# A change to a kernel

A Trainium2 kernel in Tile for eight cores. Each change is traced through the code before it is run; then its result is given, and at the end why.

## The kernel

This version passes the check below.

~~~python
import contextlib
import concourse.bass as bass
from concourse import mybir
from concourse.libnrt import PhysicalAddress, get_dma_mask_from_physical, logical_to_physical_core_id
from concourse.masks import make_identity
F32 = mybir.dt.float32
BF = mybir.dt.bfloat16
ALU = mybir.AluOpType
AF = mybir.ActivationFunctionType
AX = mybir.AxisListType
ET = mybir.EngineType
EPS = 1e-5
def input_shard_spec():
    return {"L0_attn_x": (("core_a", "core_b"), "hbm", None)}
def route(arm, rank, src=None):
    base = arm.logical - arm.logical % 8
    phys = lambda r: logical_to_physical_core_id(base + r, arm.node_id_4, trn_type="TRN2")
    pd = phys(rank)
    pa = PhysicalAddress.from_phys(pd, node_id=arm.node_id_4)
    mask = get_dma_mask_from_physical(int(arm) % 128 if src is None else phys(src), pd)
    return dict(pid=pa.pnc, routing_id=pa.rid, dma_engine_mask=mask)
def arrivals(arm, rank, srcs):
    return sum(bin(route(arm, rank, r)["dma_engine_mask"]).count("1") for r in srcs)
def kernel(tc, ins, outs):
    nc = tc.nc
    with contextlib.ExitStack() as st:
        body(tc, nc, ins, outs[0], st)
def body(tc, nc, ins, out, st):
    V, S, P, T, Y = nc.vector, nc.scalar, nc.gpsimd, nc.tensor, nc.sync
    x = ins["L0_attn_x"][:, :, :].flatten_outer_dims()
    cp = st.enter_context(tc.sbuf_pool(name="const", bufs=1))
    wk = st.enter_context(tc.sbuf_pool(name="work", bufs=8))
    pt = st.enter_context(tc.psum_pool(name="pt", bufs=2))
    pm = st.enter_context(tc.psum_pool(name="pm", bufs=4))
    pf = st.enter_context(tc.psum_pool(name="pf", bufs=2))
    dp = st.enter_context(tc.tile_pool(name="dram", bufs=1, space=bass.MemoryType.DRAM))
    st.enter_context(tc.manual_schedule(engines={ET.PE, ET.Activation, ET.DVE, ET.Pool, ET.SP}))
    def sb(shape, name, dt=F32):
        return cp.tile(shape, dt, name=name)
    stp = [sb([128, 1], f"stp{d}") for d in range(2)]
    hal = sb([128, 2], "hal", BF)
    rec = sb([128, 8, 4, 256], "rec", BF)
    P.memset(hal[:], 0.0)
    cc = st.enter_context(tc.collective(replica_groups=[list(range(8))], shared_outs=[stp[0][:], stp[1][:], hal[:], rec[:]], sems=8))
    wn = [sb([128, 2, 256], f"wn{i}", BF) for i in range(4)]
    vec = sb([128, 7, 2], "vec", BF)
    rwn = sb([8, 256], "rwn", BF)
    xt = [sb([128, 2, 256], f"xt{h}", BF) for h in range(2)]
    xj = lambda j: xt[j // 2][:, j % 2, :]
    cb = sb([128, 8], "cb", BF)
    sg, su = sb([128, 2, 128], "sg", BF), sb([128, 2, 128], "su", BF)
    wg, wu = sb([128, 8, 2, 128], "wg", BF), sb([128, 8, 2, 128], "wu", BF)
    sd, wd = sb([128, 256], "sd", BF), sb([128, 8, 256], "wd", BF)
    def ldw(i, nm, q=Y):
        q.dma_start(out=wn[i][:], in_=ins["L0_attn_" + nm][:, :].rearrange("(p k) c -> p k c", k=2))
    def ldv(i, nm):
        Y.dma_start(out=vec[:, i, :], in_=ins["L0_attn_" + nm][:].rearrange("(p k) -> p k", k=2))
    xv = x.rearrange("(h j p) c -> h p j c", h=2, j=2)
    for h in range(2):
        Y.dma_start(out=xt[h][:], in_=xv[h])
    Y.dma_start(out=rwn[:], in_=ins["L0_ffn_router_weight"][:, :])
    ldw(0, "Wk")
    ldv(0, "time_mix_k")
    ldv(1, "ln_w")
    ldv(2, "ln_b")
    ldw(2, "Wr")
    ldv(3, "time_mix_r")
    ldv(5, "time_decay")
    ldv(6, "time_first")
    Y.dma_start(out=cb[:], in_=ins["L0_ffn_correction_bias"][:].unsqueeze(0).broadcast_to([128, 8]))
    ldv(4, "time_mix_v")
    junk = sb([128, 512], "junk", BF)
    V.memset(junk[:], 0.0)
    ident = sb([128, 128], "ident", BF)
    make_identity(nc, ident[:])
    ones = sb([128, 128], "ones", BF)
    P.memset(ones[:], 1.0)
    ldw(1, "Wv", P)
    ldw(3, "Wo", P)
    P.dma_start(out=wg[:], in_=ins["L0_ffn_w_gate"][:, :, :].rearrange("e (p k) i -> p e k i", k=2))
    P.dma_start(out=wu[:], in_=ins["L0_ffn_w_up"][:, :, :].rearrange("e (p k) i -> p e k i", k=2))
    P.dma_start(out=sg[:], in_=ins["L0_ffn_sw_gate"][:, :].rearrange("(p k) i -> p k i", k=2))
    P.dma_start(out=su[:], in_=ins["L0_ffn_sw_up"][:, :].rearrange("(p k) i -> p k i", k=2))
    even = nc.vector.partition_id() % 2 == 0
    dmy = sb([128, 1], "dmy")
    S.activation(dmy[:], junk[:, 0:1], AF.Sqrt)
    warm = pm.tile([128, 512], F32, name="mm")
    def heat(n):
        for _ in range(n):
            T.matmul(warm[:], junk[:, 0:128], junk[:], start=True, stop=True)
    vf = sb([128, 2, 2], "vf")
    mx = [sb([128, 2, 2], f"mx{i}") for i in range(3)]
    mxv = sb([128, 2], "mxv")
    ww = {i: sb([128, 2, 2, 256], f"ww{i}", BF) for i in (0, 2)}
    wv = sb([128, 2, 256], "wv", BF)
    wo = sb([128, 2, 256], "wo", BF)
    vslot = {0: 0, 2: 3}
    def wT(i, ps):
        for k in range(2):
            for r in range(2):
                T.transpose(ps[:, k, r * 128:(r + 1) * 128], wn[i][:, r, k::2], ident[:])
    def wev(i, ps, ks):
        for k in ks:
            for w in range(2):
                S.activation(ww[i][:, w, k, :], ps[:, k, :], AF.Identity, scale=mx[i][:, w, k:k + 1])
    def mixv(i):
        V.tensor_copy(mx[i][:, 0, :], vec[:, vslot[i], :])
        V.tensor_scalar(mx[i][:, 1, :], vec[:, vslot[i], :], -1.0, 1.0, ALU.mult, ALU.add)
    bst = sb([128, 4, 6], "bst")
    mv = sb([128, 4, 2], "mv")
    va = sb([128, 2, 4], "va")
    rs = sb([128, 2, 4], "rs")
    xn = sb([128, 4, 256], "xn", BF)
    xr = sb([128, 4, 256], "xr", BF)
    xT = sb([128, 2, 512], "xT", BF)
    rwT = sb([128, 2, 8], "rwT", BF)
    heat(5)
    rps = pf.tile([128, 2, 8], BF, name="ffn")
    for h in range(2):
        xps = pt.tile([128, 2, 256], BF, name="tp")
        for j in range(2):
            for k in range(2):
                T.transpose(xps[:, k, j * 128:(j + 1) * 128], xj(2 * h + j)[:, k::2], ident[:])
        S.copy(xT[:, :, h * 256:(h + 1) * 256], xps[:])
    for k in range(2):
        T.transpose(rps[:, k, :], rwn[:, k::2], ident[0:8, 0:8])
    heat(2)
    for j in range(4):
        V.bn_stats(bst[:, j, :], xj(j))
        if j:
            V.bn_aggr(mv[:, j - 1, :], bst[:, j - 1, :])
    V.bn_aggr(mv[:, 3, :], bst[:, 3, :])
    V.tensor_scalar(va[:, 0, :], mv[:, :, 1], EPS, None, ALU.add)
    V.tensor_scalar(va[:, 1, :], mv[:, :, 1], 1.0 + EPS, EPS * EPS, ALU.mult, ALU.add)
    V.tensor_copy(rwT[:], rps[:])
    mixv(0)
    S.activation(va[:], va[:], AF.Sqrt)
    S.activation(dmy[:], junk[:, 0:1], AF.Silu)
    lg = pf.tile([128, 5, 8], F32, name="ffn")
    for k in range(2):
        T.matmul(lg[:, 4, :], ones[:], rwT[:, k, :], start=(k == 0), stop=(k == 1))
    for j in range(4):
        for k in range(2):
            T.matmul(lg[:, j, :], xT[:, k, j * 128:(j + 1) * 128], rwT[:, k, :], start=(k == 0), stop=(k == 1))
    wkv = pt.tile([128, 4, 256], BF, name="tp")
    wps, vps = wkv[:, 0:2, :], wkv[:, 2:4, :]
    wT(0, wps)
    wT(1, vps)
    rws, l1, sc, sfc = sb([128, 8], "rws"), sb([128, 4, 8], "l1"), sb([128, 4, 8], "sc"), sb([128, 4, 8], "sfc")
    l1r = sb([128, 4, 8], "l1r")
    bc_e = lambda ap: ap.unsqueeze(2).broadcast_to([128, 4, 8])
    bc_j = lambda ap: ap.unsqueeze(1).broadcast_to([128, 4, 8])
    def xr_(j):
        V.tensor_scalar(xr[:, j, :], xj(j), mv[:, j, 0:1], rs2[:, j:j + 1], ALU.subtract, ALU.mult)
    def xn_(j):
        V.tensor_scalar(xn[:, j, :], xj(j), mv[:, j, 0:1], rs1[:, j:j + 1], ALU.subtract, ALU.mult)
    V.reciprocal(rs[:], va[:])
    rs1, rs2 = rs[:, 0, :], rs[:, 1, :]
    for j in range(4):
        xr_(j)
    wev(0, wps, [0])
    V.tensor_copy(rws[:], lg[:, 4, :])
    V.tensor_copy(vf[:], vec[:, 1:3, :])
    V.tensor_tensor(l1[:], bc_j(rws[:]), bc_e(mv[:, :, 0]), ALU.mult)
    aT = sb([128, 2, 512], "aT", BF)
    nT = sb([128, 2, 512], "nT", BF)
    arp = [pm.tile([128, 512], BF, name="mm") for k in range(2)]
    wro = pt.tile([128, 4, 256], BF, name="tp")
    rps_r, ops = wro[:, 0:2, :], wro[:, 2:4, :]
    for j in range(4):
        for k in range(2):
            T.transpose(arp[k][:, j * 128:(j + 1) * 128], xr[:, j, k::2], ident[:])
        T.transpose(ops[:, j // 2, j % 2 * 128:(j % 2 + 1) * 128], wn[3][:, j % 2, j // 2::2], ident[:])
    wT(2, rps_r)
    V.tensor_scalar(aT[:, 0, :], arp[0][:], vf[:, 0, 0:1], vf[:, 1, 0:1], ALU.mult, ALU.add)
    V.tensor_tensor(l1[:], lg[:, 0:4, :], l1[:], ALU.subtract)
    V.tensor_scalar(aT[:, 1, :], arp[1][:], vf[:, 0, 1:2], vf[:, 1, 1:2], ALU.mult, ALU.add)
    V.scalar_tensor_tensor(l1[:], l1[:], 1e-20, bc_e(rs1), ALU.add, ALU.mult)
    wev(0, wps, [1])
    S.activation(sc[:], l1[:], AF.Silu)
    decay, first = sb([128, 2], "decay"), sb([128, 2], "first")
    tv, sl, sln = sb([128, 2, 2], "tv"), sb([128, 2, 2], "sl"), sb([128, 2, 2], "sln")
    hc = sb([128, 2], "hc", BF)
    mixv(2)
    xn_(0)
    V.tensor_copy(hc[:], aT[:, :, 511])
    xn_(1)
    V.reciprocal(l1r[:], l1[:])
    xn_(2)
    df = [sb([128, 512], f"df{k}", BF) for k in range(2)]
    xv_ = [sb([128, 512], f"xv{k}", BF) for k in range(2)]
    def diff(k):
        P.tensor_tensor(df[k][:, 1:512], aT[:, k, 1:512], aT[:, k, 0:511], ALU.subtract)
    diff(0)
    for arm in tc.SwitchCoreId([ET.Pool], n=512):
        r = arm.logical % 8
        if r % 2 == 0:
            cc.remote_dma(hal[:], hc[:], remote_sem=cc.sems[0], local_sem=cc.sems[7], **route(arm, r + 1))
        else:
            cc.wait_inc(cc.sems[0], arrivals(arm, r, [r - 1]), acquire=[hal[:]])
    P.tensor_copy(mxv[:], vec[:, 4, :])
    diff(1)
    for k in range(2):
        P.tensor_tensor(df[k][:, 0:1], aT[:, k, 0:1], hal[:, k:k + 1], ALU.subtract)
    P.memset(wd[0:1, 0, 0:1], 0.0)
    Y.dma_start(out=wd[:], in_=ins["L0_ffn_w_down"][:, :, :].rearrange("e i h -> i e h"))
    Y.dma_start(out=sd[:], in_=ins["L0_ffn_sw_down"][:, :])
    P.tensor_scalar(df[1][:], df[1][:], mxv[:, 1:2], None, ALU.mult)
    wev(2, rps_r, [0])
    wev(2, rps_r, [1])
    def kr_main(i, pss, ks=(0, 1)):
        for k in ks:
            for d, ps in enumerate(pss):
                dd = slice(d * 128, (d + 1) * 128)
                T.matmul(ps[:], ww[i][:, 0, k, dd], aT[:, k, :], start=(k == 0), stop=False, skip_group_check=True)
                T.matmul(ps[:, 1:512], ww[i][:, 1, k, dd], aT[:, k, 0:511], start=False, stop=False, skip_group_check=True)
    def kr_halo(i, pss):
        for d, ps in enumerate(pss):
            for k in range(2):
                T.matmul(ps[:, 0:1], ww[i][:, 1, k, d * 128:(d + 1) * 128], hal[:, k:k + 1], start=False, stop=(k == 1), skip_group_check=True)
    Kp = [pm.tile([128, 512], F32, name="mm") for d in range(2)]
    kr_main(0, Kp)
    hhs = {}
    def gu(j, u, mid=None, evac=None):
        tsl = slice(j * 128, (j + 1) * 128)
        es = [8] if u == 2 else range(4 * u, 4 * u + 4)
        n = len(es)
        gp = pm.tile([128, 4, 128], F32, name="mm")
        up = pm.tile([128, 4, 128], F32, name="mm") if u < 2 else gp[:, 1:2, :]
        for dst, w, ws in ((gp, wg, sg), (up, wu, su)):
            if mid is not None and dst is up:
                mid()
            for q, e in enumerate(es):
                for k in range(2):
                    lw = ws[:, k, :] if e == 8 else w[:, e, k, :]
                    T.matmul(dst[:, q, :], lw, nT[:, k, tsl], start=(k == 0), stop=(k == 1))
        a = wk.tile([128, 4, 128], BF, name="a")
        S.activation(a[:, 0:n, :], gp[:, 0:n, :], AF.Silu)
        hh = wk.tile([128, 4, 128], BF, name="hh" if u < 2 else "hs")
        hhs[j, u] = hh
        if evac is not None:
            us = wk.tile([128, 4, 128], BF, name="us")
            S.copy(us[:], up[:])
            return lambda: evac.tensor_tensor(hh[:], a[:], us[:], ALU.mult)
        return lambda: V.tensor_tensor(hh[:, 0:n, :], a[:, 0:n, :], up[:, 0:n, :], ALU.mult)
    def cmul(j, u, eng):
        hcb = wk.tile([128, 4, 128], BF, name="hcb")
        eng.tensor_tensor(hcb[:], hhs[j, u][:], cB[:, j, 4 * u:4 * u + 4, :], ALU.mult)
        hhs[j, u] = hcb
    ffns = {}
    def down(j):
        ffns[j] = pf.tile([128, 256], F32, name="ffn")
        for e in [8] + list(range(8)):
            hh = hhs[j, 2] if e == 8 else hhs[j, e // 4]
            T.matmul(ffns[j][:], hh[:, 0 if e == 8 else e % 4, :], sd[:] if e == 8 else wd[:, e, :], start=e == 8, stop=e == 7)
    Kb = sb([128, 2, 512], "Kb", BF)
    Rb, RV = sb([128, 2, 512], "Rb", BF), sb([128, 2, 512], "RV", BF)
    SS, zz = sb([128, 2, 512], "SS", BF), sb([128, 2, 512], "zz", BF)
    hi, sm = sb([128, 8, 2], "hi"), sb([128, 8, 2], "sm")
    gs, g2, gm = sb([128, 8], "gs"), sb([128, 8], "g2"), sb([128, 4, 2], "gm")
    mk, m8, mr = sb([128, 4, 8], "mk"), sb([128, 4, 8], "m8"), sb([128, 4, 8], "mr")
    e0, dn, comb = sb([128, 4, 8], "e0"), sb([128, 4], "dn"), sb([128, 4, 8], "comb", BF)
    V.tensor_tensor(sc[:], sc[:], l1r[:], ALU.mult)
    xn_(3)
    V.tensor_tensor(sfc[:], sc[:], bc_j(cb[:]), ALU.add)
    s4 = sfc[:].rearrange("p j (g q t) -> p (j g) q t", g=2, q=2)
    V.tensor_scalar(tv[:], vec[:, 5:7, :], 1e-20, None, ALU.add)
    S.activation(sl[:], tv[:], AF.Silu)
    S.activation(sln[:], tv[:], AF.Silu, scale=-1.0)
    S.copy(wv[:], vps)
    Rp = [pm.tile([128, 512], F32, name="mm") for d in range(2)]
    kr_main(2, Rp, [0])
    kr_halo(0, Kp)
    for d in range(2):
        S.copy(Kb[:, d, :], Kp[d][:])
    nps = pf.tile([128, 2, 512], BF, name="ffn")
    for k in range(2):
        for j in range(4):
            T.transpose(nps[:, k, j * 128:(j + 1) * 128], xn[:, j, k::2], ident[:])
    S.activation(df[0][:], df[0][:], AF.Identity, scale=mxv[:, 0:1])
    for k in (1, 0):
        P.tensor_tensor(xv_[k][:, 1:512], df[k][:, 1:512], aT[:, k, 0:511], ALU.add)
        P.tensor_tensor(xv_[k][:, 0:1], df[k][:, 0:1], hal[:, k:k + 1], ALU.add)
    kr_main(2, Rp, [1])
    kr_halo(2, Rp)
    for d in range(2):
        S.activation(Rb[:, d, :], Rp[d][:], AF.Tanh, scale=0.5)
    V.tensor_tensor(hi[:], s4[:, :, :, 0], s4[:, :, :, 1], ALU.max)
    V.tensor_tensor(sm[:], s4[:, :, :, 0], s4[:, :, :, 1], ALU.add)
    V.tensor_tensor(gs[:], hi[:, :, 0], hi[:, :, 1], ALU.add)
    V.tensor_tensor(g2[:], sm[:, :, 0], sm[:, :, 1], ALU.max)
    V.tensor_tensor(gs[:], gs[:], g2[:], ALU.max)
    gsv = gs[:].rearrange("p (j g) -> p j g", g=2)
    V.tensor_tensor(gm[:, :, 0], gsv[:, :, 0], gsv[:, :, 1], ALU.is_ge)
    V.tensor_tensor(gm[:, :, 1], gsv[:, :, 0], gsv[:, :, 1], ALU.is_lt)
    V.tensor_tensor(mk[:].rearrange("p j (g q) -> p (j g) q", g=2), sfc[:].rearrange("p j (g q) -> p (j g) q", g=2),
                    gm[:].rearrange("p j g -> p (j g)").unsqueeze(2).broadcast_to([128, 8, 4]), ALU.mult)
    V.tensor_copy(nT[:, 0, :], nps[:, 0, :])
    for j in range(4):
        V.max(m8[:, j, :], mk[:, j, :])
    V.tensor_copy(nT[:, 1, :], nps[:, 1, :])
    V.memset(m8[:, :, 2:8], 1e30)
    V.reciprocal(decay[:], tv[:, 0, :])
    V.reciprocal(first[:], sln[:, 1, :])
    for j in range(4):
        V.match_replace(out=mr[:, j, :], in_to_replace=m8[:, j, :], in_values=mk[:, j, :], imm_value=-1e30)
    V.tensor_tensor(decay[:], sl[:, 0, :], decay[:], ALU.mult)
    V.scalar_tensor_tensor(first[:], sl[:, 1, :], -1.0, first[:], ALU.mult, ALU.mult)
    V.scalar_tensor_tensor(e0[:], mr[:], -1e30, sc[:], ALU.is_equal, ALU.mult)
    V.tensor_reduce(dn[:], e0[:], AX.X, ALU.add)
    V.tensor_scalar(dn[:], dn[:], 1e-20, None, ALU.add)
    V.reciprocal(dn[:], dn[:])
    V.tensor_tensor(comb[:], e0[:], bc_e(dn[:]), ALU.mult)
    hh00 = gu(0, 0, evac=V)
    cps = pt.tile([8, 512], BF, name="tp")
    cT = sb([8, 512], "cT", BF)
    def comb_T():
        for j in range(4):
            T.transpose(cps[:, j * 128:(j + 1) * 128], comb[:, j, :], ident[:])
        S.copy(cT[:], cps[:])
    hh01 = gu(0, 1, comb_T, P)
    cd = dp.tile([4, 8, 128], BF, name="cd")
    Y.dma_start(out=cd[:].rearrange("j e t -> e j t"), in_=cT[:].rearrange("e (j t) -> e j t", j=4))
    cB = sb([128, 4, 8, 128], "cB", BF)
    for j in range(4):
        Y.dma_start(out=cB[:, j, :, :], in_=cd[j:j + 1, :, :].broadcast_to([128, 8, 128]))
    hh02 = gu(0, 2)
    se = [sb([128, 1], f"se{d}") for d in range(2)]
    def scan(d, init, lo=0, hi=512):
        V.tensor_tensor_scan(SS[:, d, lo:hi], decay[:, d:d + 1].broadcast_to([128, hi - lo]), Kb[:, d, lo:hi], init, ALU.mult, ALU.add)
    with tc.If(even):
        scan(0, 0.0)
        V.tensor_copy(se[0][:], SS[:, 0, 511:512])
    hh00()
    for d in range(2):
        for arm in tc.SwitchCoreId([ET.Pool], n=512):
            r = arm.logical % 8
            if r % 2 == 0:
                cc.remote_dma(stp[d][:], se[d][:], remote_sem=cc.sems[1 + d], local_sem=cc.sems[7], **route(arm, r + 1))
            else:
                cc.wait_inc(cc.sems[1 + d], arrivals(arm, r, [r - 1]), acquire=[stp[d][:]])
        if d == 0:
            hh01()
            with tc.If(even) as branch:
                scan(1, 0.0)
                V.tensor_copy(se[1][:], SS[:, 1, 511:512])
            with branch.Else():
                scan(0, stp[0][:])
    hh02()
    V.tensor_scalar(Rb[:], Rb[:], 0.5, 0.5, ALU.mult, ALU.add)
    hh10 = gu(1, 0)
    Vp = [pf.tile([128, 512], F32, name="ffn") for d in range(2)]
    for k in (1, 0):
        for d, ps in enumerate(Vp):
            T.matmul(ps[:], wv[:, k, d * 128:(d + 1) * 128], xv_[k][:], start=(k == 1), stop=(k == 0))
    for d in range(2):
        S.copy(RV[:, d, :], Vp[d][:])
    P.tensor_tensor(RV[:, 0, :], Rb[:, 0, :], RV[:, 0, :], ALU.mult)
    P.tensor_tensor(RV[:, 1, :], Rb[:, 1, :], RV[:, 1, :], ALU.mult)
    cmul(0, 0, P)
    hh10()
    with tc.If(even == 0):
        scan(1, stp[1][:], 0, 256)
    hh11 = gu(1, 1)
    def first_S(d):
        S.activation(zz[:, d, :], SS[:, d, :], AF.Identity, scale=first[:, d:d + 1])
    first_S(0)
    hh11()
    gu(1, 2)()
    cmul(0, 1, V)
    with tc.If(even == 0):
        scan(1, SS[:, 1, 255:256], 256)
    cmul(1, 0, P)
    cmul(1, 1, P)
    hh20 = gu(2, 0)
    hh20()
    V.tensor_tensor(zz[:, 0, :], zz[:, 0, :], Kb[:, 0, :], ALU.add)
    first_S(1)
    V.tensor_tensor(zz[:, 1, :], zz[:, 1, :], Kb[:, 1, :], ALU.add)
    for d in range(2):
        V.tensor_tensor(zz[:, d, :], zz[:, d, :], RV[:, d, :], ALU.mult)
    gu(2, 1)()
    gu(2, 2)()
    S.copy(wo[:].rearrange("d r (p k) -> d r k p", k=2), ops.rearrange("d r (k p) -> d r k p", k=2))
    ss = {}
    def ypsum(j):
        y = pt.tile([128, 256], F32, name="tp")
        for d in range(2):
            T.matmul(y[:], zz[:, d, j * 128:(j + 1) * 128], wo[:, d, :], start=(d == 0), stop=(d == 1))
        return y
    def yadd(j, y):
        ss[j] = wk.tile([128, 256], BF, name="s")
        V.tensor_tensor(ss[j][:], y[:], xn[:, j, :], ALU.add)
    def ymat(j):
        yadd(j, ypsum(j))
    gs_ = {}
    def down_g(j):
        down(j)
        gs_[j] = wk.tile([128, 256], BF, name="g")
        S.activation(gs_[j][:], ffns[j][:], AF.Silu)
    def fin(j):
        V.tensor_tensor(ss[j][:], ss[j][:], gs_[j][:], ALU.mult)
        V.tensor_tensor(rec[:, 0, j, :], ss[j][:], xj(j), ALU.add)
    def send(j, cs=slice(0, 256), n=1):
        for arm in tc.SwitchCoreId([ET.Pool], n=512):
            r = arm.logical % 8
            if r:
                cc.remote_dma(rec[:, r, j, cs], rec[:, 0, j, cs], remote_sem=cc.sems[3 + j], local_sem=cc.sems[7], **route(arm, 0))
            elif n:
                cc.wait_inc(cc.sems[3 + j], n * arrivals(arm, 0, range(1, 8)), acquire=[rec[:, 1:8, j, :]])
    ov = out[:, :, :].flatten_outer_dims().rearrange("(r j p) c -> p r j c", r=8, j=4)
    pid_s = nc.sync.partition_id()
    def store(j, r0=0, r1=8):
        Y.dma_start(out=ov[:, r0:r1, j, :], in_=rec[:, r0:r1, j, :], cond=(pid_s == 0))
    def tail(j):
        fin(j)
        send(j)
        store(j, 0, 1)
        store(j, 1, 8)
    down_g(0)
    cmul(2, 0, P)
    hh30 = gu(3, 0, lambda: ymat(0))
    tail(0)
    cmul(2, 1, P)
    hh30()
    down_g(1)
    ymat(1)
    tail(1)
    cmul(3, 0, P)
    gu(3, 1)()
    ymat(2)
    def down_h(j):
        gs_[j] = []
        for h in range(2):
            hs = slice(h * 128, (h + 1) * 128)
            fh = pf.tile([128, 128], F32, name="ffn")
            for n, e in enumerate(list(range(8)) + [8]):
                hh = hhs[j, 2] if e == 8 else hhs[j, e // 4]
                T.matmul(fh[:], hh[:, 0 if e == 8 else e % 4, :], sd[:, hs] if e == 8 else wd[:, e, hs], start=n == 0, stop=n == 8)
            g = wk.tile([128, 128], BF, name="gh")
            S.activation(g[:], fh[:], AF.Silu)
            gs_[j].append(g)
    def tail_h(j, mid=None):
        for h, g in enumerate(gs_[j]):
            hs = slice(h * 128, (h + 1) * 128)
            if mid is not None and h == 1:
                mid[1]()
            V.tensor_tensor(ss[j][:, hs], ss[j][:, hs], g[:], ALU.mult)
            if mid is not None and h == 0:
                mid[0]()
            V.tensor_tensor(rec[:, 0, j, hs], ss[j][:, hs], xj(j)[:, hs], ALU.add)
            send(j, hs, 2 * h)
    down_h(2)
    hh32 = gu(3, 2)
    y3 = ypsum(3)
    tail_h(2, [lambda: cmul(3, 1, V), hh32])
    yadd(3, y3)
    store(2, 0, 1)
    down_h(3)
    tail_h(3)
    store(2, 1, 8)
    store(3, 0, 1)
    store(3, 1, 8)
    for arm in tc.SwitchCoreId([ET.Pool], n=512):
        r = arm.logical % 8
        n = 6 * arrivals(arm, 0, [r]) if r else 0
        if r % 2 == 0:
            n += 3 * arrivals(arm, r + 1, [r])
        cc.wait_inc(cc.sems[7], n, acquire_for_writing=[rec[:, 0, :, :], hc[:], se[0][:], se[1][:]], block_collective=True)
~~~

## The check

Each version is built for the chip and then run in the instruction-level simulator with its race detector on. The run must end, and the outputs must be finite and agree with the reference within bounds. A version can fail by a data race, a semaphore race, a deadlock, NaN or inf, wrong values, a read of memory that it has not written, or a refusal by the build. The simulator fills memory that was never written with NaN and refuses most reads of bytes that still belong to an earlier tile. Tile gives a tile its slot at its first write; tiles of one tag take their slots in the order in which the code first writes them, while other ready work may be reordered; a deadlock over slots is found when the kernel is built.

## Change 1, to the kernel above

~~~diff
--- before.py
+++ after.py
@@ -41,7 +41,6 @@
     hal = sb([128, 2], "hal", BF)
     rec = sb([128, 8, 4, 256], "rec", BF)
     P.memset(hal[:], 0.0)
-    cc = st.enter_context(tc.collective(replica_groups=[list(range(8))], shared_outs=[stp[0][:], stp[1][:], hal[:], rec[:]], sems=8))
     wn = [sb([128, 2, 256], f"wn{i}", BF) for i in range(4)]
     vec = sb([128, 7, 2], "vec", BF)
     rwn = sb([8, 256], "rwn", BF)
@@ -55,9 +54,8 @@
         q.dma_start(out=wn[i][:], in_=ins["L0_attn_" + nm][:, :].rearrange("(p k) c -> p k c", k=2))
     def ldv(i, nm):
         Y.dma_start(out=vec[:, i, :], in_=ins["L0_attn_" + nm][:].rearrange("(p k) -> p k", k=2))
-    xv = x.rearrange("(h j p) c -> h p j c", h=2, j=2)
-    for h in range(2):
-        Y.dma_start(out=xt[h][:], in_=xv[h])
+    for j in range(4):
+        Y.dma_start(out=xj(j), in_=x[128 * j:128 * j + 128, :])
     Y.dma_start(out=rwn[:], in_=ins["L0_ffn_router_weight"][:, :])
     ldw(0, "Wk")
     ldv(0, "time_mix_k")
@@ -69,21 +67,22 @@
     ldv(6, "time_first")
     Y.dma_start(out=cb[:], in_=ins["L0_ffn_correction_bias"][:].unsqueeze(0).broadcast_to([128, 8]))
     ldv(4, "time_mix_v")
+    for h in range(2):
+        Y.dma_start(out=wu[:, 4 * h:4 * h + 4], in_=ins["L0_ffn_w_up"][4 * h:4 * h + 4, :, :].rearrange("e (p k) i -> p e k i", k=2))
+    Y.dma_start(out=sg[:], in_=ins["L0_ffn_sw_gate"][:, :].rearrange("(p k) i -> p k i", k=2))
+    Y.dma_start(out=su[:], in_=ins["L0_ffn_sw_up"][:, :].rearrange("(p k) i -> p k i", k=2))
     junk = sb([128, 512], "junk", BF)
     V.memset(junk[:], 0.0)
     ident = sb([128, 128], "ident", BF)
     make_identity(nc, ident[:])
     ones = sb([128, 128], "ones", BF)
     P.memset(ones[:], 1.0)
+    cc = st.enter_context(tc.collective(replica_groups=[list(range(8))], shared_outs=[stp[0][:], stp[1][:], hal[:], rec[:]], sems=8))
     ldw(1, "Wv", P)
     ldw(3, "Wo", P)
-    P.dma_start(out=wg[:], in_=ins["L0_ffn_w_gate"][:, :, :].rearrange("e (p k) i -> p e k i", k=2))
-    P.dma_start(out=wu[:], in_=ins["L0_ffn_w_up"][:, :, :].rearrange("e (p k) i -> p e k i", k=2))
-    P.dma_start(out=sg[:], in_=ins["L0_ffn_sw_gate"][:, :].rearrange("(p k) i -> p k i", k=2))
-    P.dma_start(out=su[:], in_=ins["L0_ffn_sw_up"][:, :].rearrange("(p k) i -> p k i", k=2))
     even = nc.vector.partition_id() % 2 == 0
     dmy = sb([128, 1], "dmy")
-    S.activation(dmy[:], junk[:, 0:1], AF.Sqrt)
+    S.activation(dmy[:], junk[:, 0:1], AF.Silu)
     warm = pm.tile([128, 512], F32, name="mm")
     def heat(n):
         for _ in range(n):
@@ -104,11 +103,11 @@
             for w in range(2):
                 S.activation(ww[i][:, w, k, :], ps[:, k, :], AF.Identity, scale=mx[i][:, w, k:k + 1])
     def mixv(i):
-        V.tensor_copy(mx[i][:, 0, :], vec[:, vslot[i], :])
-        V.tensor_scalar(mx[i][:, 1, :], vec[:, vslot[i], :], -1.0, 1.0, ALU.mult, ALU.add)
+        P.tensor_copy(mx[i][:, 0, :], vec[:, vslot[i], :])
+        P.tensor_scalar(mx[i][:, 1, :], vec[:, vslot[i], :], -1.0, 1.0, ALU.mult, ALU.add)
     bst = sb([128, 4, 6], "bst")
     mv = sb([128, 4, 2], "mv")
-    va = sb([128, 2, 4], "va")
+    va = sb([128, 4], "va")
     rs = sb([128, 2, 4], "rs")
     xn = sb([128, 4, 256], "xn", BF)
     xr = sb([128, 4, 256], "xr", BF)
@@ -125,26 +124,36 @@
     for k in range(2):
         T.transpose(rps[:, k, :], rwn[:, k::2], ident[0:8, 0:8])
     heat(2)
-    for j in range(4):
-        V.bn_stats(bst[:, j, :], xj(j))
-        if j:
-            V.bn_aggr(mv[:, j - 1, :], bst[:, j - 1, :])
+    rs1, rs2 = rs[:, 0, :], rs[:, 1, :]
+    def scales(h):
+        hs = slice(2 * h, 2 * h + 2)
+        V.tensor_scalar(va[:, hs], mv[:, hs, 1], 1.0 + EPS, EPS * EPS, ALU.mult, ALU.add)
+        P.tensor_scalar(rs2[:, hs], va[:, hs], -0.5, None, ALU.pow)
+        P.tensor_scalar(rs1[:, hs], mv[:, hs, 1], EPS, -0.5, ALU.add, ALU.pow)
+    V.bn_stats(bst[:, 0, :], xj(0))
+    V.bn_stats(bst[:, 1, :], xj(1))
+    V.bn_aggr(mv[:, 0, :], bst[:, 0, :])
+    V.bn_stats(bst[:, 2, :], xj(2))
+    V.bn_aggr(mv[:, 1, :], bst[:, 1, :])
+    V.bn_stats(bst[:, 3, :], xj(3))
+    scales(0)
+    V.bn_aggr(mv[:, 2, :], bst[:, 2, :])
+    V.tensor_copy(rwT[:], rps[:])
     V.bn_aggr(mv[:, 3, :], bst[:, 3, :])
-    V.tensor_scalar(va[:, 0, :], mv[:, :, 1], EPS, None, ALU.add)
-    V.tensor_scalar(va[:, 1, :], mv[:, :, 1], 1.0 + EPS, EPS * EPS, ALU.mult, ALU.add)
-    V.tensor_copy(rwT[:], rps[:])
+    scales(1)
     mixv(0)
-    S.activation(va[:], va[:], AF.Sqrt)
-    S.activation(dmy[:], junk[:, 0:1], AF.Silu)
+    P.tensor_copy(vf[:], vec[:, 1:3, :])
+    mixv(2)
+    P.dma_start(out=wg[:], in_=ins["L0_ffn_w_gate"][:, :, :].rearrange("e (p k) i -> p e k i", k=2))
     lg = pf.tile([128, 5, 8], F32, name="ffn")
-    for k in range(2):
-        T.matmul(lg[:, 4, :], ones[:], rwT[:, k, :], start=(k == 0), stop=(k == 1))
-    for j in range(4):
-        for k in range(2):
-            T.matmul(lg[:, j, :], xT[:, k, j * 128:(j + 1) * 128], rwT[:, k, :], start=(k == 0), stop=(k == 1))
     wkv = pt.tile([128, 4, 256], BF, name="tp")
     wps, vps = wkv[:, 0:2, :], wkv[:, 2:4, :]
     wT(0, wps)
+    for k in range(2):
+        T.matmul(lg[:, 4, :], ones[:], rwT[:, k, :], start=(k == 0), stop=(k == 1))
+    for j in range(4):
+        for k in range(2):
+            T.matmul(lg[:, j, :], xT[:, k, j * 128:(j + 1) * 128], rwT[:, k, :], start=(k == 0), stop=(k == 1))
     wT(1, vps)
     rws, l1, sc, sfc = sb([128, 8], "rws"), sb([128, 4, 8], "l1"), sb([128, 4, 8], "sc"), sb([128, 4, 8], "sfc")
     l1r = sb([128, 4, 8], "l1r")
@@ -154,13 +163,10 @@
         V.tensor_scalar(xr[:, j, :], xj(j), mv[:, j, 0:1], rs2[:, j:j + 1], ALU.subtract, ALU.mult)
     def xn_(j):
         V.tensor_scalar(xn[:, j, :], xj(j), mv[:, j, 0:1], rs1[:, j:j + 1], ALU.subtract, ALU.mult)
-    V.reciprocal(rs[:], va[:])
-    rs1, rs2 = rs[:, 0, :], rs[:, 1, :]
     for j in range(4):
         xr_(j)
     wev(0, wps, [0])
     V.tensor_copy(rws[:], lg[:, 4, :])
-    V.tensor_copy(vf[:], vec[:, 1:3, :])
     V.tensor_tensor(l1[:], bc_j(rws[:]), bc_e(mv[:, :, 0]), ALU.mult)
     aT = sb([128, 2, 512], "aT", BF)
     nT = sb([128, 2, 512], "nT", BF)
@@ -174,24 +180,21 @@
     wT(2, rps_r)
     V.tensor_scalar(aT[:, 0, :], arp[0][:], vf[:, 0, 0:1], vf[:, 1, 0:1], ALU.mult, ALU.add)
     V.tensor_tensor(l1[:], lg[:, 0:4, :], l1[:], ALU.subtract)
-    V.tensor_scalar(aT[:, 1, :], arp[1][:], vf[:, 0, 1:2], vf[:, 1, 1:2], ALU.mult, ALU.add)
+    S.activation(aT[:, 1, :], arp[1][:], AF.Identity, scale=vf[:, 0, 1:2], bias=vf[:, 1, 1:2])
+    wev(0, wps, [1])
+    hc = sb([128, 2], "hc", BF)
+    V.tensor_copy(hc[:], aT[:, :, 511])
     V.scalar_tensor_tensor(l1[:], l1[:], 1e-20, bc_e(rs1), ALU.add, ALU.mult)
-    wev(0, wps, [1])
     S.activation(sc[:], l1[:], AF.Silu)
     decay, first = sb([128, 2], "decay"), sb([128, 2], "first")
     tv, sl, sln = sb([128, 2, 2], "tv"), sb([128, 2, 2], "sl"), sb([128, 2, 2], "sln")
-    hc = sb([128, 2], "hc", BF)
-    mixv(2)
     xn_(0)
-    V.tensor_copy(hc[:], aT[:, :, 511])
+    V.reciprocal(l1r[:], l1[:])
     xn_(1)
-    V.reciprocal(l1r[:], l1[:])
-    xn_(2)
     df = [sb([128, 512], f"df{k}", BF) for k in range(2)]
     xv_ = [sb([128, 512], f"xv{k}", BF) for k in range(2)]
     def diff(k):
         P.tensor_tensor(df[k][:, 1:512], aT[:, k, 1:512], aT[:, k, 0:511], ALU.subtract)
-    diff(0)
     for arm in tc.SwitchCoreId([ET.Pool], n=512):
         r = arm.logical % 8
         if r % 2 == 0:
@@ -199,6 +202,7 @@
         else:
             cc.wait_inc(cc.sems[0], arrivals(arm, r, [r - 1]), acquire=[hal[:]])
     P.tensor_copy(mxv[:], vec[:, 4, :])
+    diff(0)
     diff(1)
     for k in range(2):
         P.tensor_tensor(df[k][:, 0:1], aT[:, k, 0:1], hal[:, k:k + 1], ALU.subtract)
@@ -261,9 +265,10 @@
     mk, m8, mr = sb([128, 4, 8], "mk"), sb([128, 4, 8], "m8"), sb([128, 4, 8], "mr")
     e0, dn, comb = sb([128, 4, 8], "e0"), sb([128, 4], "dn"), sb([128, 4, 8], "comb", BF)
     V.tensor_tensor(sc[:], sc[:], l1r[:], ALU.mult)
-    xn_(3)
+    xn_(2)
     V.tensor_tensor(sfc[:], sc[:], bc_j(cb[:]), ALU.add)
     s4 = sfc[:].rearrange("p j (g q t) -> p (j g) q t", g=2, q=2)
+    xn_(3)
     V.tensor_scalar(tv[:], vec[:, 5:7, :], 1e-20, None, ALU.add)
     S.activation(sl[:], tv[:], AF.Silu)
     S.activation(sln[:], tv[:], AF.Silu, scale=-1.0)
~~~

### Trace

1. Hunks in order.
 - `cc = st.enter_context(tc.collective(...))` moves from just after `P.memset(hal[:], 0.0)` to after `P.memset(ones[:], 1.0)`.
 - The `x` load becomes four DMAs into `xj(j)`.
 - `wu` loads in two halves on SP. `sg` and `su` move to SP. `wg` stays on Pool but is issued later.
 - The Sqrt activations go, and `dmy` becomes a Silu warm-up.
 - `mixv` moves to Pool.
 - `va` shrinks to `[128, 4]`, and `scales(h)` computes `rs1`, `rs2` on Pool with `ALU.pow`.
 - `wT(0, wps)` now precedes the `lg` matmuls (tags "ffn" and "tp").
 - `vf` is written by Pool.
 - `aT[:, 1, :]` is evacuated by ScalarE, and `hc` is copied earlier.
 - `diff(0)` moves behind the hal switch, and `xn_(2)`, `xn_(3)` move later.

2. The collective. Can a peer's write into `hal` arrive before the local memset and be erased? `P.memset(hal[:], 0.0)` is still written before the `enter_context`, and only Pool-side setup now sits between them. The first remote write is `cc.remote_dma(hal[:], hc[:], ...)` in the switch, after the collective is entered. `stp` and `rec` get no local access between the old and new place. No use of `cc` precedes its new line: the first is `cc.sems[0]` in that switch. The memset-before-share order is kept, and the counts on `sems[0]`, `sems[7]` do not change.

3. Input loads. Old view: `"(h j p) c -> h p j c"` with h=2, j=2, so row = 256h + 128j + p lands in `xt[h][p, j, :]`. New: j=0 puts rows 0..127 in `xt[0][:, 0, :]`; j=1 puts 128..255 in `xt[0][:, 1, :]`; j=3 puts 384..511 in `xt[1][:, 1, :]`. These are the same bytes. `x` is already flattened to rows, so the two-index slice has shape [128, 256] on both sides.

4. Weights. `wu[:, 4 * h:4 * h + 4]` leaves the last two dims whole, [128, 4, 2, 128]; the source is 4 experts rearranged to p, e, k, i with the same shape. h=0 covers 0..3 and h=1 covers 4..7, so all eight are written. `wg`, `sg`, `su` keep full-tile loads. Their first readers are the matmuls in `gu(0, 0, evac=V)`, `gu(0, 1, ...)` and `gu(0, 2)`, much later in the code. Tile makes the load semaphores. No cast is added: HWDGE cannot cast, per the Trainium skill (DMA: Bandwidth & Descriptors), but the tiles are BF and the passing code already loads BF weights such as `Wk` and router rows on `Y` into BF tiles. Do `w_up`, `sw_gate`, `sw_up` share that dtype? Their dtype is not printed; the passing code loads `ffn_w_down` and `ffn_sw_down`, sister weights, through `Y` into BF tiles, so one float dtype across these weights is the natural reading. A residue of doubt stays, since `setup_float32` hides it.

5. The statistics. V order: stats 0, stats 1, aggr 0, stats 2, aggr 1, stats 3, then `scales(0)` reading `mv[:, 0:2, 1]`. Aggregates 0 and 1 are both written by then. Then aggr 2, `rwT`, aggr 3, and `scales(1)` reading `mv[:, 2:4, 1]`, both written. `va[:, 0:2]` and `va[:, 2:4]` are each written by V before Pool reads that slice. All eight columns of `rs` get a value: `rs2` and `rs1` for each h. Nothing still indexes `va` with three dims; the old Sqrt and reciprocal lines are gone.

6. Is the value the same? Old `rs2` = 1/sqrt(var·(1+EPS)+EPS²); new is that sum to the power -0.5. Old `rs1` = 1/sqrt(var+EPS); new is add EPS, then pow -0.5. The bases are positive, so no NaN comes from the power. Equal up to rounding.

7. Is the operand legal? `P.tensor_scalar(..., ALU.pow)` reads and writes only SBUF fp32, so the Pool ban on PSUM is not touched. `mixv` and `vf` on Pool read `vec` in SBUF (bf16 to fp32), also allowed. Whether pow is offered on Pool's `tensor_scalar` the Trainium skill does not say; this is a residual build risk, not a finding.

8. Names. `rs1, rs2` is now bound before `scales` is called and before `xr_`, `xn_` and `bc_e(rs1)`. `hc = sb(...)` stands before its copy. `vf` is created earlier and filled by Pool before the `aT` lines in program order, and `mx[0]` before `wev(0, wps, [0])`. `mixv(2)` fills `mx[2]` before `wev(2, rps_r, [0])`.

9. PSUM slots. "ffn" has two: `rps` first, `lg` second, whatever place `lg` has relative to `wT(0)`. `nps` comes third and takes the slot of `rps`, whose reader is the `rwT` copy, earlier on V. "tp" has two: the two `xps`, then `wkv` and `wro`, freed by `S.copy(xT...)`. "mm" has four: `warm`, `arp[0]`, `arp[1]`, `Kp[0]`, and then `Kp[1]` on the slot of `warm`. First-write order within every tag is unchanged.

10. Could the in-order engines now wait in a circle? Pool: `scales` waits on V's `va`; then `mixv(0)`, `vf`, `mixv(2)` wait on SP loads; `wg` issues; the switch waits on `hc`. V: `xr_` waits on Pool's `rs2`, which precedes the switch. PE: the `arp` transposes wait on `xr`. S: `wev(0, wps, [0])` needs `mx[0]` and `wps`, both earlier; then `aT[:, 1, :]` needs `arp[1]` and `vf`. V's `hc` copy needs that `aT` half and its own. Pool's switch then needs `hc`. Every arrow points to something earlier, so there is no cycle. The odd core's wait depends on the even core's send.

11. Banks. V reads `arp[0]` and S reads `arp[1]` possibly at once. ScalarE reading against VectorE reading in one bank × quadrant is a collision by the Trainium skill (PSUM — Partial Sum Buffer). The two are separate "mm" tiles, each 1 KiB padded to a bank, so they lie in different banks. `wps` and `vps` share a bank between S reads and PE writes; reordering the `lg` matmuls does not change that pair, and Tile serialises two engines on one bank of one tensor.

12. ScalarE `Identity` with `scale=vf[:, 0, 1:2]`, `bias=vf[:, 1, 1:2]` computes scale·in + bias, as mult then add did. Its operands are [128, 1] fp32 in SBUF, the bf16 PSUM read is allowed, and the output is SBUF.

13. Moved Pool and V work. `diff(0)` writes `df[0][:, 1:512]` after the switch and before column 0 and the later S scaling of `df[0]`. `xn_(2)`, `xn_(3)` still precede the `nps` transposes in the code, so all four slices are written before PE reads them. `l1r` is read after the reciprocal, and `sc` still comes after `l1`.

14. Weighing. No fault was found. The riskiest new access is the early `hc` copy, since `aT[:, :, 511]` now has two writing engines; V's `aT[:, 0, :]` and the `S.activation(aT[:, 1, :], ...)` line both precede it in code, and Tile makes the cross-engine wait. What remains is pow on Pool and the unseen dtype of the SP-loaded weights, both refusals by the build if they fell badly. The forecast is a pass.

Verdict before the run: it passes the check (chance of passing: 86 in 100).

### Result

The version was refused by the build.

~~~text
AssertionError: tensor_scalar on nc.gpsimd: op0=pow and op1=bypass must each be one of bypass, add, subtract, mult, max, min, is_equal, is_gt, is_ge, is_le, is_lt, the Pool engine's TENSOR_SCALAR op set (neuron-cc: NCC_IXCG966 "Instruction engine check failed (Pool)"; a bit-vector op pair is a Vector-engine-only form there, NCC_IBIR766). not_equal and the bit-vector ops run on nc.vector.tensor_scalar; divide, pow, mod and abs_max on neither engine's tensor_scalar
~~~

## Trying a fix

Step 7 left pow on Pool open as a build risk; the message settles it. Its op0=pow with op1=bypass is the line for rs2 in scales, called as scales(0), where no second op is given. The next line, for rs1, has op0=add and op1=pow, and would be refused for the same reason. Moving both to nc.vector does not help, because the message bars pow from both engines' tensor_scalar. A repair has to supply the power -0.5 of both sums from legal parts. Sqrt on ScalarE followed by a VectorE reciprocal does so, as the passing kernel did. Kept inside scales(h), it keeps the change's split into halves. The first sum then needs a place of its own, so va gets its second row back.

~~~diff
--- before.py
+++ after.py
@@ -108,5 +108,5 @@
     bst = sb([128, 4, 6], "bst")
     mv = sb([128, 4, 2], "mv")
-    va = sb([128, 4], "va")
+    va = sb([128, 2, 4], "va")
     rs = sb([128, 2, 4], "rs")
     xn = sb([128, 4, 256], "xn", BF)
@@ -128,7 +128,8 @@
     def scales(h):
         hs = slice(2 * h, 2 * h + 2)
-        V.tensor_scalar(va[:, hs], mv[:, hs, 1], 1.0 + EPS, EPS * EPS, ALU.mult, ALU.add)
-        P.tensor_scalar(rs2[:, hs], va[:, hs], -0.5, None, ALU.pow)
-        P.tensor_scalar(rs1[:, hs], mv[:, hs, 1], EPS, -0.5, ALU.add, ALU.pow)
+        V.tensor_scalar(va[:, 0, hs], mv[:, hs, 1], EPS, None, ALU.add)
+        V.tensor_scalar(va[:, 1, hs], mv[:, hs, 1], 1.0 + EPS, EPS * EPS, ALU.mult, ALU.add)
+        S.activation(va[:, :, hs], va[:, :, hs], AF.Sqrt)
+        V.reciprocal(rs[:, :, hs], va[:, :, hs])
     V.bn_stats(bst[:, 0, :], xj(0))
     V.bn_stats(bst[:, 1, :], xj(1))
~~~

No pow is left, and every op in scales already ran in the passing kernel. Row 0 feeds rs1 and row 1 feeds rs2, with all eight columns written. V now waits for ScalarE in each half, but the ScalarE work ahead of it needs only input loads and the xps transposes, so no circle forms. The extra row holds 16 bytes a partition. A second fault behind the refusal, in the moved loads or Pool work, is the main risk. Chance of passing: 87 in 100.

The patched version passed the check.

The run confirms that the patched version builds and passes the check; it was not run on a chip. The patch cures the fault: both pow forms are gone. It gives up the removal of `AF.Sqrt` and the Pool computation of `rs1` and `rs2`, but keeps the halves. The forecast's "needs only input loads and the xps transposes" is false: `S.activation(dmy[:], junk[:, 0:1], AF.Silu)` also needs `V.memset(junk[:], 0.0)`, which waits for nothing on ScalarE.

## Why change 1 failed

The deciding rule comes from the message: Pool's `tensor_scalar` accepts a fixed list of ops, both of its ops must be on that list, and pow is not. Before the change, the two reciprocal square roots came from `S.activation(va[:], va[:], AF.Sqrt)` and `V.reciprocal(rs[:], va[:])`, so no `tensor_scalar` in the kernel held a pow.

On a chip. The build refuses this version, so no program exists and nothing reaches a chip.

The trace in hindsight. Step 7 named the right line and the right question, then closed it as "a residual build risk, not a finding". It settled legality only for memory and dtype; for the ALU op on that engine and instruction it was left open. Step 14 repeated the doubt and still forecast a pass.

The printed code gave a warning, though not the rule: every `tensor_scalar` in the passing kernel uses add, mult or subtract. Pow was the only ALU op in the change that the passing kernel does not use.

The other doubt, in steps 4 and 14, about the dtype of the weights moved to SP, did not come true: the patched version keeps those loads and passes.

Step 2 says that "only Pool-side setup" lies between the memset and the collective. SP loads and `V.memset(junk[:], 0.0)` lie there too, without touching `hal`.

To carry over. When a change puts arithmetic on Pool's `tensor_scalar`, check each of its ops, the second as well as the first, against the set that this form accepts there; pow is not in it, and VectorE's `tensor_scalar` does not take it either.
